# A change to a kernel

A Trainium2 kernel in Tile for eight cores. Each change is traced through the code before it is run; then its result is given, and at the end why.

## The inputs

From the reference program:

~~~python
kernel_name = 'mk_conv_seq_d2_conv_nchw384_93e2cc'
def setup_float32(seed: int = 0):
    np.random.seed(seed)
    _w = jnp.asarray
    def _rec_inputs():
        import jax
        import jax.numpy as jnp
        _gk = jax.random.key(0)
        x = 7.572e-06 + 1 * jax.random.normal(jax.random.fold_in(_gk, 1), (32, 384, 28, 28), jnp.float32)
        return x
    x = _rec_inputs()
    def _L0_conv_setup():
        import jax, jax.numpy as jnp
        import numpy as np
        C = 384
        H = 4 * C
        EPS_LN = 1e-06
        EPS_GRN = 1e-06
        key = jax.random.key(0)
        ks = jax.random.split(key, 8)
        x = jax.random.normal(ks[0], (32, C, 28, 28), dtype=jnp.float32)
        dw_w = jax.random.normal(ks[1], (C, 1, 7, 7), dtype=jnp.float32) * 0.02
        dw_b = jnp.zeros((C,), dtype=jnp.float32)
        ln_g = jnp.ones((C,), dtype=jnp.float32)
        ln_b = jnp.zeros((C,), dtype=jnp.float32)
        w1 = jax.random.normal(ks[2], (C, H), dtype=jnp.float32) * 0.02
        b1 = jnp.zeros((H,), dtype=jnp.float32)
        grn_g = jnp.zeros((H,), dtype=jnp.float32)
        grn_b = jnp.zeros((H,), dtype=jnp.float32)
        w2 = jax.random.normal(ks[3], (H, C), dtype=jnp.float32) * 0.02
        b2 = jnp.zeros((C,), dtype=jnp.float32)
        return {'x': x, 'dw_w': dw_w, 'dw_b': dw_b, 'ln_g': ln_g, 'ln_b': ln_b, 'w1': w1, 'b1': b1, 'grn_g': grn_g, 'grn_b': grn_b, 'w2': w2, 'b2': b2}
    _L0_conv_all = _L0_conv_setup()
    _L0_conv_in = {k: v for k, v in _L0_conv_all.items() if k in ('dw_w', 'dw_b', 'ln_g', 'ln_b', 'w1', 'b1', 'grn_g', 'grn_b', 'w2', 'b2', )}
    del _L0_conv_all
    def _L1_conv_setup():
        import jax, jax.numpy as jnp
        import numpy as np
        B, C, H, W_SP = (32, 384, 64, 64)
        R = 8
        STD = 0.02
        key = jax.random.key(0)
        ks = jax.random.split(key, 6)
        return {'x': jax.random.normal(ks[0], (B, C, H, W_SP), dtype=jnp.float32), 'W1': jax.random.normal(ks[1], (R, C), dtype=jnp.float32) * STD, 'W2_1': jax.random.normal(ks[2], (R, C // R), dtype=jnp.float32) * STD, 'W2_2': jax.random.normal(ks[3], (R,), dtype=jnp.float32) * STD, 'W3': jax.random.normal(ks[4], (R, C), dtype=jnp.float32) * STD, 'Wfc': jax.random.normal(ks[5], (C, 3 * R), dtype=jnp.float32) * STD}
    _L1_conv_all = _L1_conv_setup()
    _L1_conv_in = {k: v for k, v in _L1_conv_all.items() if k in ('W1', 'W2_1', 'W2_2', 'W3', 'Wfc', )}
    del _L1_conv_all
    return {
        "x": x,
        "L0_conv_dw_w": _L0_conv_in["dw_w"],
        "L0_conv_dw_b": _L0_conv_in["dw_b"],
        "L0_conv_ln_g": _L0_conv_in["ln_g"],
        "L0_conv_ln_b": _L0_conv_in["ln_b"],
        "L0_conv_w1": _L0_conv_in["w1"],
        "L0_conv_b1": _L0_conv_in["b1"],
        "L0_conv_grn_g": _L0_conv_in["grn_g"],
        "L0_conv_grn_b": _L0_conv_in["grn_b"],
        "L0_conv_w2": _L0_conv_in["w2"],
        "L0_conv_b2": _L0_conv_in["b2"],
        "L1_conv_W1": _L1_conv_in["W1"],
        "L1_conv_W2_1": _L1_conv_in["W2_1"],
        "L1_conv_W2_2": _L1_conv_in["W2_2"],
        "L1_conv_W3": _L1_conv_in["W3"],
        "L1_conv_Wfc": _L1_conv_in["Wfc"],
    }
def setup_inputs():
    return {k: jnp.asarray(v).astype(jnp.bfloat16) for k, v in setup_float32(0).items()}
~~~

## The kernel

This version passes the check below.

~~~python
from concourse import mybir, bass, masks
from concourse.libnrt import PhysicalAddress, get_dma_mask_from_physical, logical_to_physical_core_id
BF = mybir.dt.bfloat16
F32 = mybir.dt.float32
U32 = mybir.dt.uint32
ET = mybir.EngineType
ACT = mybir.ActivationFunctionType
ALU = mybir.AluOpType
AX = mybir.AxisListType
G8 = [list(range(8))]
def input_shard_spec():
    a = ("core_a", "core_b", "hbm")
    return {"L0_conv_dw_w": (a, None, None, None), "L0_conv_dw_b": (a,)}
def kernel(tc, ins, outs):
    nc = tc.nc
    x, out = ins["x"], outs[0]
    xf = x[:, :, :, :].rearrange("n c h w -> n c (h w)")
    of = out[:, :, :, :].rearrange("n c h w -> n c (h w)")
    pid_s = nc.sync.partition_id()
    pid_a = nc.scalar.partition_id()
    T0 = logical_to_physical_core_id(0, 0)
    MASK = [0] + [get_dma_mask_from_physical(logical_to_physical_core_id(r, 0), T0) for r in range(1, 8)]
    with (
        tc.sbuf_pool(name="per", bufs=1) as per,
        tc.tile_pool(name="dr", bufs=1, space=bass.MemoryType.DRAM) as dr,
        tc.sbuf_pool(name="lnp", bufs=2) as lnp,
        tc.sbuf_pool(name="lny", bufs=1) as lny,
        tc.psum_pool(name="pmm", bufs=2) as pmm,
        tc.psum_pool(name="pm2", bufs=1) as pm2,
        tc.psum_pool(name="psm", bufs=2) as psm,
        tc.manual_schedule(engines={ET.PE, ET.DVE, ET.Activation, ET.Pool, ET.SP}),
    ):
        vs = dr.tile([48, 640], BF, name="vs")
        yrt = [per.tile([128, 5488], BF, name=f"yrt{i}") for i in range(2)]
        yr = [yrt[k // 2][:, 2688 * (k % 2):2688 * (k % 2) + 2688].rearrange("p (r b c) -> p r b c", r=8, b=7) for k in range(4)]
        xrt = per.tile([128, 4, 3, 784], BF, name="xrt")
        xres = [xrt[:, k, :, :] for k in range(4)]
        ident = per.tile([128, 128], BF, name="ident")
        sel = per.tile([128, 112], BF, name="sel")
        neghalf = per.tile([128, 7], F32, name="neghalf")
        warm = per.tile([128, 1], F32, name="warm")
        half = per.tile([128, 12], F32, name="half")
        ones = per.tile([128, 128], F32, name="ones")
        w1 = per.tile([128, 3, 1536], BF, name="w1")
        w2 = per.tile([128, 12, 384], BF, name="w2")
        b2t = per.tile([128, 5], F32, name="b2t")
        prm = per.tile([128, 45], F32, name="prm")
        gbb = per.tile([128, 12], BF, name="gbb")
        b1, gg = prm[:, 0:12], prm[:, 12:24]
        big = [0]
        def bank2():
            big[0] = (big[0] + 1) % 3
            if big[0]:
                return pmm.tile([128, 2, 512], F32, name="pm", tag="mm")
            return pm2.tile([128, 2, 512], F32, name="pn", tag="m2")
        lng, lnb, b2 = prm[:, 36:39], prm[:, 39:42], prm[:, 42:45]
        aT = per.tile([128, 3, 3, 8], BF, name="aT")
        fc = per.tile([128, 3, 24], BF, name="fc")
        fcT = per.tile([8, 3, 384], BF, name="fcT")
        scl = per.tile([8, 3], F32, name="scl")
        w22 = per.tile([8, 1], BF, name="w22")
        pv = per.tile([48, 128], BF, name="pv")
        aW = per.tile([8, 3, 384], BF, name="aW")
        w21 = per.tile([8, 48], BF, name="w21")
        def ln_stats(k):
            st = lnp.tile([128, 7, 6], F32, name="st")
            mv = lnp.tile([128, 7, 2], F32, name="mv")
            rs = lnp.tile([128, 7], F32, name="rs")
            for b in range(7):
                nc.vector.bn_stats(out=st[:, b, :], in_=yr[k][:, :, b, :])
                yield
            for b in range(7):
                nc.vector.bn_aggr(out=mv[:, b, :], in_=st[:, b, :])
            nc.vector.tensor_scalar_add(rs[:], mv[:, :, 1], 1e-6)
            nc.gpsimd.tensor_tensor(out=rs[:, 0:4], in0=rs[:, 0:4], in1=neghalf[:, 0:4], op=ALU.pow)
            nc.gpsimd.tensor_tensor(out=rs[:, 4:7], in0=rs[:, 4:7], in1=neghalf[:, 4:7], op=ALU.pow)
            yield mv, rs
        def ln_norm(k, mv, rs):
            yn = lny.tile([128, 7, 8, 48], BF, name="yn")
            for b in range(7):
                nc.vector.tensor_scalar(out=yn[:, b, :, :], in0=yr[k][:, :, b, :], scalar1=mv[:, b, 0:1], scalar2=rs[:, b:b + 1],
                                        op0=ALU.subtract, op1=ALU.mult)
            return yn
        def ln_t(yn, ynT, i, dve, pt=None):
            ynf = yn[:].rearrange("p b r c -> p b (r c)")
            (b0, nb_), j = ((0, 4), (4, 3))[i // 3], i % 3
            if pt is None:
                pt = psm.tile([128, 448], F32, name="pt2", tag="s")
            for b in range(nb_):
                nc.tensor.matmul(pt[:, 112 * b:112 * b + 112], ynf[:, b0 + b, 128 * j:128 * j + 128], sel[:], start=True, stop=True)
            o, i_ = ynT[:, j, 112 * b0:112 * (b0 + nb_)], pt[:, 0:112 * nb_]
            if dve:
                nc.vector.tensor_scalar(out=o, in0=i_, scalar1=lng[:, j:j + 1], scalar2=lnb[:, j:j + 1], op0=ALU.mult, op1=ALU.add)
            else:
                nc.scalar.activation(out=o, in_=i_, func=ACT.Identity, bias=lnb[:, j:j + 1], scale=lng[:, j:j + 1])
        early = tc.sbuf_pool(name="early", bufs=1)
        with early as ea, tc.collective(replica_groups=G8, shared_outs=yr, sems=3, stream="x") as cx:
            dw = ea.tile([48, 7, 7], BF, name="dw")
            dwb = ea.tile([48, 1], BF, name="dwb")
            vt = ea.tile([48, 640], BF, name="vt")
            xr = [ea.tile([96, 4, 784], BF, name=f"xr{k}") for k in range(4)]
            TG = (16, 16, 16)
            T = [ea.tile([113, n, 384], BF, name=f"T{i}") for i, n in enumerate(TG)]
            TC = [(T[i], c) for i, n in enumerate(TG) for c in range(n)]
            xTf = [ea.tile([113, 336 * n], BF, name=f"xT{i}") for i, n in enumerate((8, 8, 8, 8))]
            xT = [v[:].rearrange("p (c n b) -> p c n b", c=48, b=7) for v in xTf]
            ys = [ea.tile([128, n, 7, 48], BF, name=f"y{i}") for i, n in enumerate((8, 8, 8, 8))]
            junk = ea.tile([128, 512], BF, name="junk")
            one = ea.tile([128, 1], BF, name="one")
            v0 = vs[:]
            def load_x(k, n2, eng, pid):
                eng.dma_start(out=xr[k][48 * n2:48 * n2 + 48, :, :],
                              in_=xf[8 * k + n2:8 * k + 8:2, bass.ds(pid * 48, 48), :].rearrange("m c f -> c m f"))
            def load_T(i, hi, eng):
                c0 = sum(TG[:i])
                src = bass.AP(v0.tensor, v0.offset + c0 * 640 + 128, [[1, 28], [640, TG[i]], [1, 256]])
                eng.dma_start(out=T[i][28 * hi:28 * hi + 28, :, 128 - 32 * hi:384 - 32 * hi], in_=src)
            def load_Tb(i, eng):
                c0 = sum(TG[:i])
                eng.dma_start(out=T[i][112:113, :, 128:256], in_=vs[c0:c0 + TG[i], 512:640].unsqueeze(0))
            def clear_T(i, eng):
                for e0, e1 in ((0, 128), (288, 384)):
                    eng.memset(T[i][0:112, :, :].bitcast(F32)[:, :, e0 // 2:e1 // 2], 0.0)
            nc.sync.dma_start(out=dw[:], in_=ins["L0_conv_dw_w"][:, 0, :, :])
            nc.scalar.dma_start(out=dwb[:], in_=ins["L0_conv_dw_b"][:].unsqueeze(1))
            nc.vector.memset(warm[:], 0.0)
            nc.vector.memset(one[:], 1.0)
            nc.vector.memset(junk[:].bitcast(F32), 0.0)
            nc.vector.memset(vt[:, 0:512].bitcast(F32), 0.0)
            clear_T(0, nc.vector)
            nc.vector.tensor_copy(vt[:, 156:156 + 224].rearrange("p (i j) -> p i j", j=32)[:, :, 0:7], dw[:])
            nc.vector.tensor_copy(vt[:, 512:640], dwb[:].to_broadcast([48, 128]))
            clear_T(1, nc.vector)
            nc.vector.memset(xTf[0][96:113, :].bitcast(U32), 0x3F803F80)
            masks.make_identity(nc, ident[:])
            clear_T(2, nc.gpsimd)
            nc.scalar.activation(out=warm[:], in_=warm[:], func=ACT.Gelu)
            def spin(n):
                p = bank2()
                for _ in range(n):
                    nc.tensor.matmul(p[:, 0, :], junk[:, 0:128], junk[:], start=True, stop=True)
            load_x(0, 0, nc.sync, pid_s)
            load_x(0, 1, nc.scalar, pid_a)
            nc.scalar.copy(xTf[1][96:113, :], one[96:113, :].to_broadcast([17, 2688]))
            nc.sync.dma_start(out=vs[:], in_=vt[:])
            load_x(1, 0, nc.sync, pid_s)
            load_x(1, 1, nc.sync, pid_s)
            for i in range(3):
                for hi in range(4):
                    load_T(i, hi, nc.sync)
            for k in range(2, 4):
                load_x(k, 0, nc.sync, pid_s)
                load_x(k, 1, nc.sync, pid_s)
            r0 = 0
            for nm, n in (("b1", 12), ("grn_g", 12), ("grn_b", 12), ("ln_g", 3), ("ln_b", 3), ("b2", 3)):
                nc.gpsimd.dma_start(out=pv[r0:r0 + n, :], in_=ins["L0_conv_" + nm][:].rearrange("(j p) -> j p", p=128))
                r0 += n
            for i in range(3):
                load_Tb(i, nc.gpsimd)
            nc.gpsimd.memset(sel[:], 1.0)
            nc.gpsimd.affine_select(out=sel[:].rearrange("p (a b) -> p a b", a=4), in_=sel[:].rearrange("p (a b) -> p a b", a=4),
                                    pattern=[[32, 4], [1, 28]], compare_op=ALU.is_equal, fill=0.0, base=-127, channel_multiplier=1)
            nc.gpsimd.memset(neghalf[:], -0.5)
            nc.gpsimd.memset(half[:], 0.5)
            nc.gpsimd.memset(b2t[:], 0.0)
            nc.gpsimd.memset(ones[:], 1.0)
            nc.gpsimd.memset(scl[:], 1.0)
            nc.gpsimd.dma_start(out=fc[:], in_=ins["L1_conv_Wfc"][:, :].rearrange("(j p) r -> p j r", p=128))
            nc.gpsimd.dma_start(out=aW[:, 0, :], in_=ins["L1_conv_W1"][:, :])
            nc.gpsimd.dma_start(out=aW[:, 2, :], in_=ins["L1_conv_W3"][:, :])
            nc.gpsimd.dma_start(out=w21[:], in_=ins["L1_conv_W2_1"][:, :])
            nc.gpsimd.dma_start(out=w22[:], in_=ins["L1_conv_W2_2"][:].unsqueeze(1))
            def xpose(k, m):
                if m % 2:
                    pt = psm.tile([128, 512], F32, name="px", tag="s")[0:112, :]
                else:
                    pt = bank2()[0:112, 0, :]
                pt = pt.bitcast(BF)[:, 0:672].rearrange("p (b c) -> p b c", b=7)
                for b in range(7):
                    nc.tensor.transpose(pt[:, b, :], xr[k][:, m, 112 * b:112 * b + 112], ident[0:96, 0:96])
                o = xT[k][0:112, :, 2 * m:2 * m + 2, :]
                o, i_ = o.rearrange("p c n b -> p n c b"), pt.rearrange("p b (n c) -> p n c b", n=2)
                if m % 2 == 0 and k < 3:
                    nc.vector.tensor_copy(o, i_)
                else:
                    nc.scalar.copy(o, i_)
            def conv(o, c, i):
                Tc, cc = TC[c]
                xc = xT[i][:, c, :, :]
                nc.tensor.matmul(o, Tc[:, cc, 128:256], xc, start=True, stop=False)
                nc.tensor.matmul(o[:, :, 0:6], Tc[0:112, cc, 256:384], xc[0:112, :, 1:7], start=False, stop=False)
                nc.tensor.matmul(o[:, :, 1:7], Tc[0:112, cc, 0:128], xc[0:112, :, 0:6], start=False, stop=True)
            def convp(i, c0):
                pc = bank2()
                for ci in range(16):
                    conv(pc[:, ci // 8, 56 * (ci % 8):56 * (ci % 8) + 56].rearrange("p (n b) -> p n b", b=7), c0 + ci, i)
                for g in range(2):
                    c1 = c0 + 8 * g
                    o, i_ = ys[i][:, :, :, c1:c1 + 8].rearrange("p n b c -> p c (n b)"), pc[:, g, 0:448].rearrange("p (c m) -> p c m", c=8)
                    if g == 0 and i < 2:
                        nc.vector.tensor_copy(o, i_)
                    else:
                        nc.scalar.copy(o, i_)
            def exch(k, src, sem):
                return cx.remote_dma_broadcast_einops(yr[k].rearrange("p r b c -> p r (b c)"), src.rearrange("p s b c -> p s (b c)"),
                                                      remote_sem=sem, rearrange="R p S e -> S p R e")
            def prep(i):
                if i == 0:
                    pp = psm.tile([128, 45], BF, name="pp", tag="s")
                    nc.tensor.transpose(pp[:], pv[0:45, :], ident[0:45, 0:45])
                    nc.vector.tensor_copy(prm[:], pp[:])
                    nc.vector.tensor_copy(gbb[:], pp[:, 24:36])
                elif i == 4:
                    pa = psm.tile([128, 3, 3, 8], BF, name="pa", tag="s")
                    for s in range(3):
                        for j in range(3):
                            nc.tensor.transpose(pa[:, s, j, :], aW[:, s, 128 * j:128 * j + 128], ident[0:8, 0:8])
                    nc.vector.tensor_copy(aT[:], pa[:])
                else:
                    s = i - 1
                    pf = psm.tile([8, 3, 128], BF, name="pf", tag="s")
                    for j in range(3):
                        nc.tensor.transpose(pf[:, j, :], fc[:, j, 8 * s:8 * s + 8], ident[:])
                    nc.vector.tensor_copy(fcT[:, s, :].rearrange("p (j c) -> p j c", j=3), pf[:])
            spin(11)
            for k in range(2):
                for m in range(4):
                    xpose(k, m)
            spin(3)
            am = aW[:, 1, :].rearrange("p (r g) -> p r g", g=48)
            nc.gpsimd.tensor_copy(am, w21[:].unsqueeze(1).to_broadcast([8, 8, 48]))
            nc.gpsimd.affine_select(out=am, in_=am, pattern=[[-1, 8], [0, 48]], compare_op=ALU.is_equal, fill=0.0, base=0, channel_multiplier=1)
            nc.gpsimd.tensor_copy(scl[:, 1:2], w22[:])
            for i in range(2, 4):
                nc.gpsimd.memset(xTf[i][96:113, :].bitcast(U32), 0x3F803F80)
            for c0 in range(0, 32, 16):
                convp(0, c0)
                convp(1, c0)
            prep(0)
            convp(0, 32)
            n0 = exch(0, ys[0][:], cx.sems[0])
            convp(1, 32)
            n1 = exch(1, ys[1][:], cx.sems[1])
            pid_g = nc.gpsimd.partition_id()
            nc.gpsimd.dma_start(out=w1[:], in_=ins["L0_conv_w1"][:, :].rearrange("(j p) f -> p j f", p=128))
            nc.gpsimd.dma_start(out=w2[:], in_=ins["L0_conv_w2"][:, :].rearrange("(j p) f -> p j f", p=128))
            for k in range(4):
                nc.gpsimd.dma_start(out=xres[k], in_=xf[bass.ds(pid_g + 8 * k, 1), :, :].rearrange("n (j c) f -> c (n j) f", j=3))
            for k, m in ((2, 0), (2, 1), (2, 2), (2, 3), (3, 0), (3, 1)):
                xpose(k, m)
            convp(2, 0)
            xpose(3, 2)
            xpose(3, 3)
            cx.wait_inc(cx.sems[0], n0, acquire=[yr[0]])
            r = list(ln_stats(0))[-1]
            cx.wait_inc(cx.sems[1], n1, acquire=[yr[1]])
            st1 = ln_stats(1)
            for _ in range(3):
                next(st1)
            yn = ln_norm(0, *r)
            yT = lnp.tile([128, 3, 784], BF, name="ynT")
            convp(2, 16)
            convp(2, 32)
            n2 = exch(2, ys[2][:], cx.sems[2])
            convp(3, 0)
            convp(3, 16)
            ln_t(yn, yT, 0, True)
            ln_t(yn, yT, 1, True)
            convp(3, 32)
            for i in range(2, 6):
                ln_t(yn, yT, i, i % 2 == 0, bank2()[:, 0, :] if i > 3 else None)
            n2 += exch(3, ys[3][:], cx.sems[2])
            cx.wait_inc(cx.sems[2], n2, acquire=[yr[2], yr[3]])
        with (
            tc.sbuf_pool(name="late", bufs=2, reuse_waits="tile") as la,
            tc.sbuf_pool(name="gp", bufs=9, reuse_waits="tile") as gp,
            tc.sbuf_pool(name="zp", bufs=5, reuse_waits="tile") as zp,
            tc.sbuf_pool(name="land", bufs=1, reuse_waits="tile") as lp,
        ):
            lda = [lp.tile([128, 7, 784], BF, name=f"ld{j}")[:] for j in range(3)]
            ldb = [yrt[0][:], yrt[1][:], xrt[:, 0:3, :, :].rearrange("p k j f -> p (k j f)")[:, 0:5488]]
            ldb = [v.rearrange("p (n f) -> p n f", n=7) for v in ldb]
            ja = lp.tile([128, 784], BF, name="ja")
            jd = lp.tile([128, 784], BF, name="jd")
            LAG = 5
            SQA = ((1, 3, 5, 8), (2, 3, 4, 6, 7, 8), (2, 3, 4, 6, 7, 8), (2, 3, 4, 6, 10))
            G = [[None] * 4 for _ in range(4)]
            ss = [None] * 4
            w2s = [None] * 4
            z = [[None] * 3 for _ in range(4)]
            zs = [None] * 4
            stt = [None] * 4
            pm = [None]
            pend = []
            mid = {}
            PX = ((0, 400), (400, 656), (656, 784))
            zsteps = set()
            def mlp1(k, f, ynT):
                if f == 0:
                    ss[k] = la.tile([128, 12], F32, name="ss")
                if f % 3 == 0:
                    G[k][f // 3] = gp.tile([128, 3, 784], BF, name="G")
                g = G[k][f // 3][:, f % 3, :]
                p = bank2() if k == 0 else pmm.tile([128, 2, 512], F32, name="pm", tag="mm")
                for h, j in [(h, j) for h in range(2) for j in range(3)] if (k, f) == (0, 0) else [(h, j) for j in range(3) for h in range(2)]:
                    nc.tensor.matmul(p[:, h, 0:392], w1[:, j, 128 * f:128 * f + 128], ynT[:, j, 392 * h:392 * h + 392],
                                     start=(j == 0), stop=(j == 2))
                nc.scalar.activation(out=g.rearrange("p (h q) -> p h q", h=2), in_=p[:, :, 0:392], func=ACT.Gelu, bias=b1[:, f:f + 1], scale=1.0)
                if f in SQA[k]:
                    nc.scalar.activation(out=ja[:], in_=g, func=ACT.Square, accum_out=ss[k][:, f:f + 1])
                else:
                    pend.append(lambda: nc.vector.tensor_tensor_reduce(out=jd[:], in0=g, in1=g, scale=1.0, scalar=0.0, op0=ALU.mult, op1=ALU.add,
                                                                       accum_out=ss[k][:, f:f + 1]))
            def grn_pow(k, gx, f0, f1):
                if 0 not in gx:
                    gx[0] = la.tile([128, 12], F32, name="gx")
                nc.gpsimd.tensor_tensor(out=gx[0][:, f0:f1], in0=ss[k][:, f0:f1], in1=half[:, f0:f1], op=ALU.pow)
            def grn(k, gx):
                pg = psm.tile([128, 12], F32, name="pg", tag="s")
                nc.tensor.matmul(pg[:], ones[:], gx[:], start=True, stop=True)
                mg = la.tile([128, 1], F32, name="mg")
                nc.vector.tensor_reduce(out=mg[:], in_=pg[:], axis=AX.X, op=ALU.add)
                nc.vector.tensor_scalar(out=mg[:], in0=mg[:], scalar1=1.0 / 1536, scalar2=1e-6, op0=ALU.mult, op1=ALU.add)
                nc.vector.reciprocal(mg[:], mg[:])
                sc = la.tile([128, 12], F32, name="sc")
                nc.vector.scalar_tensor_tensor(out=sc[:], in0=gx[:], scalar=mg[:], in1=gg, op0=ALU.mult, op1=ALU.mult)
                nc.vector.tensor_scalar_add(sc[:], sc[:], 1.0)
                w2s[k] = la.tile([128, 12, 384], BF, name="w2s")
                def scale(f0, f1):
                    for f in range(f0, f1):
                        nc.vector.tensor_scalar(out=w2s[k][:, f, :], in0=w2[:, f, :], scalar1=sc[:, f:f + 1], scalar2=None, op0=ALU.mult)
                scale(0, 2 if k == 3 else 12)
                if k == 3:
                    for f in (2, 3):
                        nc.scalar.activation(out=w2s[k][:, f, :], in_=w2[:, f, :], func=ACT.Copy, scale=sc[:, f:f + 1])
                    at(12 * 4 + 3, lambda: scale(4, 5))
                    late.append(lambda: scale(6, 9))
                    at(12 * 4 + 2, lambda: nc.scalar.activation(out=w2s[k][:, 5, :], in_=w2[:, 5, :], func=ACT.Copy, scale=sc[:, 5:6]))
                    at(12 * 4 + 7, lambda: scale(9, 12))
            def p2(k, j):
                if (k, j) in ((2, 2), (3, 1), (3, 2)):
                    return pmm.tile([128, 2, 512], F32, name="pm", tag="mm")
                return pm2.tile([128, 2, 512], F32, name="pn", tag="m2")
            def mlp2(k, c):
                j, q = c // 4, c % 4
                if c == 0:
                    stt[k] = la.tile([128, 3, 5], F32, name="stt")
                if q == 0:
                    pm[0] = p2(k, j)
                p = pm[0]
                if k > 1 and j == 2:
                    if q > 1:
                        pm[0] = p2(k, 0 if k + q == 6 else 2)
                    a, b = PX[max(q - 1, 0)]
                    for f in (range(6 * q, 6 * q + 6) if q < 2 else range(12)):
                        nc.tensor.matmul(pm[0][:, 0, 0:b - a], w2s[k][:, f, 128 * j:128 * j + 128], G[k][f // 3][:, f % 3, a:b],
                                         start=(f == 0), stop=(f == 11))
                    return
                for i, (f, h) in enumerate([(f, h) for f in range(3 * q, 3 * q + 3) for h in range(2)]):
                    if (k, c, i) in mid:
                        mid[k, c, i]()
                    nc.tensor.matmul(p[:, h, 0:392], w2s[k][:, f, 128 * j:128 * j + 128], G[k][f // 3][:, f % 3, 392 * h:392 * h + 392],
                                     start=(f == 0), stop=(f == 11))
            def stat_dve(k, j):
                z[k][j] = zp.tile([128, 784], F32, name="z")
                zj = z[k][j][:]
                if k < 2 or j < 2:
                    nc.vector.tensor_tensor_reduce(out=zj.rearrange("p (h q) -> p h q", h=2), in0=pm[0][:, :, 0:392],
                                                   in1=xres[k][:, j, :].rearrange("p (h q) -> p h q", h=2), scale=1.0,
                                                   scalar=-3.0e38, op0=ALU.add, op1=ALU.max, accum_out=stt[k][:, 1, j:j + 1])
                    nc.vector.tensor_reduce(out=stt[k][:, 2, j:j + 1], in_=zj, axis=AX.X, op=ALU.min)
            def stat_act(k, j):
                o = ja
                if k > 1 and j == 0:
                    zs[k] = o = la.tile([128, 784], BF, name="zs")
                nc.scalar.activation(out=o[:], in_=z[k][j][:], func=ACT.Copy, scale=1.0 / 784, accum_out=stt[k][:, 0, j:j + 1])
            def stat_px(k, h):
                a, b = PX[h]
                zh, t = z[k][2][:, a:b], stt[k]
                src, dst = 2 + h, (3, 4, 2)[h]
                nc.vector.tensor_tensor_reduce(out=zh, in0=pm[0][:, 0, 0:b - a], in1=xres[k][:, 2, a:b], scale=1.0,
                                               scalar=t[:, 1, src:src + 1] if h else -3.0e38, op0=ALU.add, op1=ALU.max,
                                               accum_out=t[:, 1, dst:dst + 1])
                nc.scalar.activation(out=ja[:, a:b], in_=zh, func=ACT.Copy, scale=1.0 / 784, accum_out=t[:, 0, dst:dst + 1])
                nc.vector.tensor_scalar(out=jd[:, a:b], in0=zh, scalar1=0.0, scalar2=t[:, 2, src:src + 1] if h else 3.0e38, op0=ALU.add, op1=ALU.min,
                                        accum_out=t[:, 2, dst:dst + 1])
            def gate_a(k):
                sb = la.tile([128, 3, 5], BF, name="sb")
                n = 5 if k > 1 else 3
                nc.vector.tensor_tensor(out=sb[:, :, 0:n], in0=stt[k][:, :, 0:n], in1=b2t[:, 0:n].unsqueeze(1).to_broadcast([128, 3, n]), op=ALU.add)
                pc = psm.tile([128, 8], F32, name="pcm", tag="s")
                for s in range(3):
                    m = n if s == 0 else 3
                    for j in range(m):
                        nc.tensor.matmul(pc[0:8, s:s + 1], aT[:, s, min(j, 2), :], sb[:, s, j:j + 1], start=(j == 0), stop=(j == m - 1))
                cb = la.tile([8, 3], BF, name="cb")
                nc.vector.tensor_tensor(out=cb[:], in0=pc[0:8, 0:3], in1=scl[:], op=ALU.mult)
                return cb
            def gate_b(k, cb):
                pl = psm.tile([128, 8], F32, name="pl", tag="s")
                for j in range(3):
                    for s in range(3):
                        nc.tensor.matmul(pl[:, j:j + 1], fcT[:, s, 128 * j:128 * j + 128], cb[:, s:s + 1], start=(s == 0), stop=(s == 2))
                lg = la.tile([128, 3], F32, name="lg")
                nc.vector.tensor_tensor(out=lg[:], in0=pl[:, 0:3], in1=b2t[:, 0:3], op=ALU.add)
                if k < 2:
                    nc.vector.tensor_scalar(out=lg[:], in0=lg[:], scalar1=0.5, scalar2=None, op0=ALU.mult)
                return lg, [la.tile([128, 784], BF, name=f"o{j}") for j in range(3)]
            def sigm(k, j, lg, o):
                zj = z[k][j][:]
                if k < 2:
                    nc.scalar.activation(out=zj, in_=zj, func=ACT.Tanh, bias=lg[:, j:j + 1], scale=0.5)
                    return
                for a, b in ((0, 392), (392, 784)) if (k, j) == (3, 1) else ((0, 784),):
                    nc.scalar.activation(out=o[j][:, a:b], in_=zj[:, a:b], func=ACT.Sigmoid, bias=lg[:, j:j + 1], scale=1.0)
            def affine(k, j, o):
                nc.vector.tensor_scalar(out=o[j][:], in0=z[k][j][:], scalar1=0.5, scalar2=0.5, op0=ALU.mult, op1=ALU.add)
            def route(arm):
                rank = arm.logical % 8
                base = arm.logical - rank
                t0 = PhysicalAddress.from_phys(logical_to_physical_core_id(base, 0), node_id=0)
                mask = get_dma_mask_from_physical(arm.pa.phys, t0.phys)
                n = [get_dma_mask_from_physical(logical_to_physical_core_id(base + r, 0), t0.phys).bit_count() for r in range(8)]
                return rank, n, dict(pid=t0.pnc, routing_id=t0.rid, dma_engine_mask=mask)
            def own(k, o, j, a=0, b=784):
                nc.sync.dma_start(out=of[8 * k, 128 * j:128 * j + 128, a:b], in_=o[j][:, a:b])
            def store(k, ld, j, r0, r1, a, b):
                nc.sync.dma_start(out=of[8 * k + r0:8 * k + r1, 128 * j:128 * j + 128, a:b].rearrange("n c f -> c n f"),
                                  in_=ld[j][:, r0 - 1:r1 - 1, a:b])
            def gather(k, o):
                parts = [(j, 0, 784, j) for j in range(3)]
                with tc.collective(replica_groups=G8, shared_outs=lda, sems=len(parts), stream=f"g{k}", alternate_barrier_sems=True) as cg:
                    for arm in tc.SwitchCoreId([ET.Pool, ET.SP], n=128):
                        rank, n, to = route(arm)
                        if rank:
                            for j, a, b, sm in parts:
                                cg.remote_dma(lda[j][:, rank - 1, a:b], o[j][:, a:b], remote_sem=cg.sems[sm], **to)
                            continue
                        cg.wait_entry_barrier(synchronizes=lda)
                        for j, a, b, sm in parts:
                            own(k, o, j)
                            cg.wait_inc(cg.sems[sm], sum(n[1:]), acquire=[lda[j][:, 0:7, a:b]])
                            store(k, lda, j, 1, 8, a, b)
            live = {}
            late = []
            def presend(k):
                ld = ldb if k == 2 else lda
                ldl = la.tile([128, 7, 1], F32, name="ldl")
                if k == 2:
                    parts = [(1, 0, 784, 2), (2, 0, 784, 3)]
                else:
                    parts = [(1, 0, 784, 2), (2, 0, 392, 3), (2, 392, 784, 4)]
                sh = [*ld, ldl[:]]
                cm = tc.collective(replica_groups=G8, shared_outs=sh, sems=(4, 6)[k - 2], stream=f"g{k}", alternate_barrier_sems=True)
                cg = cm.__enter__()
                live[k] = ld, ldl, parts, cm, cg
                for arm in tc.SwitchCoreId([ET.Pool], n=128):
                    rank, n, to = route(arm)
                    if rank:
                        cg.remote_dma(ld[0][:, rank - 1, :], zs[k][:], remote_sem=cg.sems[0], **to)
                    else:
                        cg.wait_entry_barrier(synchronizes=sh)
            def finish(k, lg, o):
                ld, ldl, parts, cm, cg = live.pop(k)
                if True:
                    for arm in tc.SwitchCoreId([ET.Pool, ET.SP, ET.Activation], n=128):
                        rank, n, to = route(arm)
                        if rank:
                            cg.remote_dma(ldl[:, rank - 1, :], lg[:, 0:1], remote_sem=cg.sems[0], **to)
                            for j, a, b, sm in parts:
                                cg.remote_dma(ld[j][:, rank - 1, a:b], o[j][:, a:b], remote_sem=cg.sems[(1 if k == 2 or j == 1 else 5) if rank == 1 else sm], **to)
                            continue
                        cg.wait_inc(cg.sems[0], 2 * sum(n[1:]), acquire=[ldl[:], ld[0]])
                        if k == 2:
                            cg.wait_inc(cg.sems[1], len(parts) * n[1], acquire=[ld[j][:, 0:1, :] for j in (1, 2)])
                        else:
                            cg.wait_inc(cg.sems[1], n[1], acquire=[ld[1][:, 0:1, :]])
                            cg.wait_inc(cg.sems[5], 2 * n[1], acquire=[ld[2][:, 0:1, :]])
                        if k == 2:
                            own(k, o, 1)
                        else:
                            own(k, o, 1, 0, 392)
                            own(k, o, 1, 392, 784)
                        own(k, o, 2)
                        store(k, ld, 1, 1, 2, 0, 784)
                        nc.scalar.activation(out=o[0][:], in_=z[k][0][:], func=ACT.Sigmoid, bias=lg[:, 0:1], scale=1.0)
                        for r in range(7):
                            nc.scalar.activation(out=ld[0][:, r, :], in_=ld[0][:, r, :], func=ACT.Sigmoid, bias=ldl[:, r, :], scale=784.0)
                        own(k, o, 0)
                        store(k, ld, 2, 1, 2, 0, 784)
                        store(k, ld, 0, 1, 3, 0, 784)
                        for i, (j, a, b, sm) in enumerate(parts):
                            if i + 1 < len(parts) and parts[i + 1][3] == sm:
                                continue
                            m = sum(p[3] == sm for p in parts)
                            a = 0 if m > 1 else a
                            cg.wait_inc(cg.sems[sm], m * sum(n[2:]), acquire=[ld[j][:, 1:7, a:b]])
                            store(k, ld, j, 2, 8, a, b)
                            if j == 1:
                                store(k, ld, 0, 3, 8, 0, 784)
                cm.__exit__(None, None, None)
            hooks = {}
            def at(t, fn):
                hooks.setdefault(t, []).append(fn)
            LN = {}
            def sched_ln(k, t0, n, t1, t2):
                def start():
                    LN[k] = [st1 if k == 1 else ln_stats(k), None, None, None]
                def stat_step():
                    LN[k][1] = next(LN[k][0])
                def norm():
                    LN[k][2] = ln_norm(k, *LN[k][1])
                    LN[k][3] = lnp.tile([128, 3, 784], BF, name="ynT")
                at(t0, start)
                for i in range(5 if k == 1 else 8):
                    at(t0 + i // n, stat_step)
                at(t1, norm)
                for i in range(6):
                    ti = t2 + ((-1, 0, 1, 2, 3, 3)[i] if k == 1 else i // 2)
                    zsteps.add(ti)
                    at(ti, lambda i=i: ln_t(LN[k][2], LN[k][3], i, i % 2 == 0))
            LN[0] = [None, None, None, yT]
            for i, t in ((1, 0), (2, 4), (3, 11), (4, 13)):
                at(t, lambda i=i: prep(i))
            sched_ln(1, 0, 8, 3, 7)
            for k in range(4):
                e = 12 * (k + 1)
                gx = {}
                for f0, f1, t0 in ((0, 6, 7), (6, 9, 10), (9, 11, 11), (11, 12, 11)):
                    at(e - 12 + t0, lambda k=k, gx=gx, f0=f0, f1=f1: grn_pow(k, gx, f0, f1))
                at(e + (2, 1, 1, 1)[k], lambda k=k, gx=gx: grn(k, gx[0]))
                d0 = e + LAG
                for j in range(3):
                    if k < 2 or j < 2:
                        at(d0 + 4 * j + 3, lambda k=k, j=j: stat_dve(k, j))
                        zsteps.add(d0 + 4 * j + 3)
                        at(d0 + 4 * j + 4, lambda k=k, j=j: stat_act(k, j))
                    else:
                        at(d0 + 4 * j + 1, lambda k=k: (stat_dve(k, 2), stat_px(k, 0)))
                        at(d0 + 4 * j + 2, lambda k=k: stat_px(k, 1))
                        at(d0 + 4 * j + 3, lambda k=k: stat_px(k, 2))
                if k < 2:
                    sched_ln(k + 2, e + 3, 2, e + 7, e + 8)
                g0 = d0 + (13, 13, 13, 12)[k]
                ob = {}
                def ga(k=k, ob=ob):
                    ob[0] = gate_a(k)
                def gb(k=k, ob=ob):
                    ob[1] = gate_b(k, ob[0])
                if k == 2:
                    mid[3, 1, 3] = lambda ga=ga: (ga(), late.pop()())
                    mid[3, 2, 1] = gb
                elif k == 1:
                    mid[2, 1, 3] = ga
                    at(g0, gb)
                else:
                    at(g0, ga)
                    at(g0 + (k < 3), gb)
                for j in range(k > 1, 3):
                    at(d0 + (16, 13, 14, 12)[k] + j * (k < 2), lambda k=k, j=j, ob=ob: sigm(k, j, *ob[1]))
                    if k < 2:
                        at(d0 + (17, 14)[k] + j, lambda k=k, j=j, ob=ob: affine(k, j, ob[1][1]))
                at(d0 + (19, 16, 14, 12)[k], lambda k=k, ob=ob: finish(k, *ob[1]) if k > 1 else gather(k, ob[1][1]))
                if k > 1:
                    at(d0 + (12, 4)[k - 2], lambda k=k: presend(k))
            at(12 * 4, lambda: nc.scalar.activation(out=warm[:], in_=warm[:], func=ACT.Sigmoid))
            for t in range(12 * 5 + LAG + 1):
                if t < 48:
                    mlp1(t // 12, t % 12, LN[t // 12][3][:])
                if t not in zsteps:
                    while pend:
                        pend.pop(0)()
                u = t - 12 - LAG
                if 0 <= u < 48:
                    mlp2(u // 12, u % 12)
                if t == 12:
                    pb2 = psm.tile([128, 16], F32, name="pb2", tag="s")
                    for j in range(3):
                        for f in range(12):
                            nc.tensor.matmul(pb2[:, j:j + 1], w2[:, f, 128 * j:128 * j + 128], gbb[:, f:f + 1], start=(f == 0), stop=(f == 11))
                    nc.vector.tensor_tensor(out=b2t[:, 0:3], in0=pb2[:, 0:3], in1=b2, op=ALU.add)
                for fn in hooks.get(t, ()):
                    fn()
                while pend:
                    pend.pop(0)()
~~~

## The check

Each version is built for the chip and then run in the instruction-level simulator with its race detector on. The run must end, and the outputs must be finite and agree with the reference within bounds. A version can fail by a data race, a semaphore race, a deadlock, NaN or inf, wrong values, a read of memory that it has not written, or a refusal by the build. The simulator fills memory that was never written with NaN and refuses most reads of bytes that still belong to an earlier tile. Tile gives a tile its slot at its first write; tiles of one tag take their slots in the order in which the code first writes them, while other ready work may be reordered; a deadlock over slots is found when the kernel is built.

## Change 1, to the kernel above

~~~diff
--- before.py
+++ after.py
@@ -99,7 +99,7 @@
             dwb = ea.tile([48, 1], BF, name="dwb")
             vt = ea.tile([48, 640], BF, name="vt")
             xr = [ea.tile([96, 4, 784], BF, name=f"xr{k}") for k in range(4)]
-            TG = (16, 16, 16)
+            TG = (8, 16, 24)
             T = [ea.tile([113, n, 384], BF, name=f"T{i}") for i, n in enumerate(TG)]
             TC = [(T[i], c) for i, n in enumerate(TG) for c in range(n)]
             xTf = [ea.tile([113, 336 * n], BF, name=f"xT{i}") for i, n in enumerate((8, 8, 8, 8))]
@@ -516,7 +516,7 @@
                     at(t0 + i // n, stat_step)
                 at(t1, norm)
                 for i in range(6):
-                    ti = t2 + ((-1, 0, 1, 2, 3, 3)[i] if k == 1 else i // 2)
+                    ti = t2 + ((-1, 0, 1, 2, 3, 4)[i] if k == 1 else i // 2)
                     zsteps.add(ti)
                     at(ti, lambda i=i: ln_t(LN[k][2], LN[k][3], i, i % 2 == 0))
             LN[0] = [None, None, None, yT]
~~~

### Trace

1. Hunk 1 changes `TG` from (16, 16, 16) to (8, 16, 24). It touches the tiles `T0`–`T2`, the table `TC`, and `load_T`, `load_Tb` and `clear_T`. Hunk 2 moves step i = 5 of `sched_ln` for k == 1 from t2 + 3 to t2 + 4. It touches `zsteps`, `hooks`, one `ln_t` (psum tag "s", the second half of `ynT`), and through `zsteps` the flush of `pend`.

2. Hunk 1, space. The tiles hold n·384·2 bytes per partition: 6144 + 12288 + 18432 = 36864, the same as 3·12288. The sum of TG stays 48, so `TC` has 48 entries, and c = 0 gives (T0, 0), c = 8 gives (T1, 0), c = 24 gives (T2, 0), c = 47 gives (T2, 23).

3. Hunk 1, loads. `c0 = sum(TG[:i])` gives 0, 8, 24. The source is offset by c0·640 + 128 with `[640, TG[i]]`. For i = 2, hi = 3 the last element is at 47·640 + 128 + 27 + 255 = 30490, inside 48·640 = 30720. The destination columns 32:288 lie inside 384. `load_Tb` takes rows 24:48 for i = 2. Does each load find zeros on both sides? `clear_T(i, ...)` clears all TG[i] channels of columns 0:128 and 288:384; the loads for hi = 0..3 cover 128:384, 96:352, 64:320 and 32:288. The union per row is the full 384, and the overlap with the memsets is a tracked write after write.

4. Hunk 1, readers. `convp(0, 0)` takes channels 0..15, now from T0 and T1; `convp(0, 16)` takes 16..23 from T1 and 24..31 from T2. `conv` reads whichever tile `TC[c]` names, and all loads precede it in the code. The values are unchanged. The larger `clear_T(2, nc.gpsimd)` is an ordinary SBUF memset. This hunk closes.

5. Hunk 2, the LN data. `sched_ln(1, 0, 8, 3, 7)` has t2 = 7, so the `ln_t` steps fall at 6, 7, 8, 9, 10 and now 11 (formerly 10). Does `mlp1` for k = 1 read `ynT` before its last piece? `mlp1(1, 0, ...)` is at t = 12, and the hooks of t = 11 are issued before that. The write of `ynT[:, 2, 448:784]` comes first, so the data of `ynT` is sound.

6. Hunk 2, `zsteps`. The old set held 6..10 from k = 1; the others are 20, 24, 28 from `stat_dve` of k = 0, 20..22 from `sched_ln(2, ...)`, and later ones. The value 11 is now new in the set. In the main loop `if t not in zsteps` guards the first `while pend: pend.pop(0)()`; the second flush stands after `for fn in hooks.get(t, ()): fn()`. At t = 11 the queued work is therefore issued only after the hooks.

7. What is queued at t = 11? `mlp1(0, 11, ...)` tests `f in SQA[k]` with SQA[0] = (1, 3, 5, 8). 11 is not among them, so the `tensor_tensor_reduce` with `accum_out=ss[0][:, 11:12]` is appended to `pend`. Nothing else writes column 11 of `ss[0]`.

8. Which hooks run at t = 11? For k = 0, e = 12, so `grn_pow` is registered at e − 12 + t0: (0, 6) at 7, (6, 9) at 10, (9, 11) at 11 and (11, 12) at 11. The last one reads `ss[k][:, f0:f1]` = `ss[0][:, 11:12]` on Pool. Its writer is still in the Python list and has not been traced. So the read comes first in program order, and the dependency tracker sees the later reduce only as a write after a read.

9. Were the other z-step reads covered? At t = 7 the read is columns 0:6, and f = 5 was done at t = 5. At t = 10 it is 6:9, with f = 8 done at t = 8. At t = 11 columns 9 and 10 were flushed by the end of t = 10. Only column 11 is exposed. For k = 1 and 2 the same hook is at t = 23 and 35, which are absent from `zsteps` (20, 21, 22, 24 and 32, 33, 34, 36 surround them), so those flush early.

10. What does column 11 hold? `ss[0]` is a fresh tile of the `late` pool, with a slot taken at the write for f = 1 or f = 0. The pool opens after `early` is closed, so its bytes are likely those of an early tile, or else bytes never written. Either is a read of bytes that `ss[0]` never wrote. No schedule avoids it, because the order is fixed in the trace. A NaN would follow only if such a read were let through to `gx` and `grn`.

11. Weighing: hunk 1 is sound, and the LN move is sound for its own data. Putting 11 into `zsteps` delays the column-11 reduce past its `grn_pow` reader, with certainty. The forecast is a refused read of unwritten or foreign bytes, with NaN as the runner-up.

Verdict before the run: it reads memory that it has not written, or goes out of bounds (chance of passing: 3 in 100).

### Result

The version read memory that it had not written, or went out of bounds.

~~~text
concourse.bass_interp.WorkerFailure: Worker process crashed during simulation: 1 (exit code 1), 2 (exit code 1), 3 (exit code 1), 4 (exit code 1), 5 (exit code 1), 6 (exit code 1), 7 (exit code 1), 8 (exit code 1)
Worker 1 raised RuntimeError: Attempt to read data for sbuf tensor ss_1114 (id: 61) accessed memory that's potentially conflicting with
- dw_149 (line 98, id: 28)
(The other workers' errors are in this exception's `raised`, and on stderr.)
~~~

## Trying a fix

Steps 6 to 10 found it: the refused `ss_1114` (id 61) is `ss[0]`, whose unwritten column 11 still belongs in part to `dw_149` (line 98, id 28). The repair must trace queued reduces before each `grn_pow` read; flushing there keeps the moved `ln_t` ahead of them.

~~~diff
--- before.py
+++ after.py
@@ -315,4 +315,6 @@
                 if 0 not in gx:
                     gx[0] = la.tile([128, 12], F32, name="gx")
+                while pend:
+                    pend.pop(0)()
                 nc.gpsimd.tensor_tensor(out=gx[0][:, f0:f1], in0=ss[k][:, f0:f1], in1=half[:, f0:f1], op=ALU.pow)
             def grn(k, gx):
~~~

At t = 11 the hooks run `prep(3)`, the moved `ln_t`, then `grn_pow`, which now issues the column-11 reduce before either Pool read. At 7 and 10 the flush only comes before a `grn_pow` instead of after it; elsewhere `pend` is already empty. No tile is added. The new order of the two "s" tiles at t = 11 needs only earlier readers, and the `TG` total stays 48, so a hidden second fault is unlikely. Chance of passing: 93 in 100.

The patched version passed the check.

The run confirms the cure in the simulator; the patched version was not run on a chip. Both hunks stay, untested alone. "elsewhere `pend` is already empty" is false: 22 and 34 are in `zsteps` and have a `grn_pow`, and each queues f = 10. The flush there, as at 7 and 10, is not needed: the columns read are 6:9, 0:6 at 7, and their writes are already traced. By the code, moving k = 0's last `grn_pow` to t = 12 would also serve, since the second flush of t = 11 comes before it and `grn` runs at 14; this was not run.

## Why change 1 failed

By the code and the check's description, dependencies follow traced order, so a read traced before its write does not wait for it. Before the change 11 lay outside `zsteps`, and the first flush preceded the hooks.

A chip would also take a stale column 11 into `gx`. `grn_g` is zero here, so garbage that leaves `gx` finite would drop out of `sc`; NaN or inf would not. No chip was run.

The trace in hindsight. The forecast was right. Steps 6 to 9 decided it, and they hold. Recounted, `zsteps` holds 20, 21, 22, 24, 28, 32, 33, 34 and 36 but neither 23 nor 35, and 47 is absent too, so only k = 0 is exposed. Step 10 left open whether the bytes belonged to an early tile or were never written; the message names `dw`, so some of them belonged to an early tile. The patched version still has TG = (8, 16, 24), which supports steps 2 to 4 in the simulator. It also keeps the `ln_t` of i = 5 at t = 11, which supports step 5. The runner-up, NaN, was not reached.

To carry over. When a hook's step number also feeds a set that postpones queued work, as `zsteps` postpones `pend`, list what is queued at each newly added step and check that no hook of that step reads its result.
